# A change to a kernel

A Trainium2 kernel in Tile for eight cores. Each change is traced through the code before it is run; then its result is given, and at the end why.

## The inputs

From the reference program:

~~~python
kernel_name = 'mk_early_fusion_d1_tok_img768_r4_aaea8b'
~~~

The reference program's inputs, by name, type and shape, before any split over the cores:

~~~text
x: bfloat16 [8, 3, 96, 96]
txt: bfloat16 [8, 128, 192]
L0_tok_proj_w: bfloat16 [192, 768]
L0_tok_proj_b: bfloat16 [192]
L0_tok_pos_embed: bfloat16 [1, 36, 192]
L0_attn_e: bfloat16 [2, 512, 192]
L0_attn_p: bfloat16 [2, 512, 192]
L0_attn_ln_w: bfloat16 [192]
L0_attn_W_qk: bfloat16 [12, 192]
L0_attn_W_o: bfloat16 [192, 2304]
L0_attn_wte: bfloat16 [50257, 192]
L0_ffn_ln_w: bfloat16 [192]
L0_ffn_w_router: bfloat16 [192, 16]
L0_ffn_wi: bfloat16 [16, 192, 768]
L0_ffn_wo: bfloat16 [16, 768, 192]
~~~

## The kernel

This version passes the check below.

~~~python
import math
import concourse.bass as bass
from concourse import mybir
C8 = ("core_a", "core_b", "hbm")
BF = mybir.dt.bfloat16
F16 = mybir.dt.float16
F32 = mybir.dt.float32
ALU = mybir.AluOpType
ACTF = mybir.ActivationFunctionType
AX = mybir.AxisListType.X
E = 192
H = 12
NEXP = 16
V = 50257
NW = 9408
G8 = [list(range(8))]
EPS1, EPS2 = 1e-5, 1e-6
def input_shard_spec():
    return {
        "x": (C8, None, None, None),
        "txt": (C8, None, None),
        "L0_attn_W_o": (None, C8),
        "L0_attn_wte": (None, C8),
        "L0_ffn_wi": (C8, None, None),
        "L0_ffn_wo": (C8, None, None),
    }
def kernel(tc, ins, outs):
    nc = tc.nc
    out = outs[0]
    V_, A_, P_, T_, S_ = nc.vector, nc.scalar, nc.gpsimd, nc.tensor, nc.sync
    with tc.sbuf_pool(name="sb", bufs=1) as sb, tc.psum_pool(name="pw_", bufs=3) as pw_, tc.psum_pool(name="ps_", bufs=3) as ps_, tc.psum_pool(name="pa_", bufs=2) as pa_:
        ms = tc.manual_schedule(engines={mybir.EngineType.PE, mybir.EngineType.Pool})
        ms.__enter__()
        def st(shape, dt, name):
            return sb.tile(shape, dt, name=name)
        def ps(shape, dt, name, tag="w"):
            return {"w": pw_, "s": ps_, "a": pa_}[tag].tile(shape, dt, name=name, tag=tag)
        def warm(n):
            junk = ps([128, 480], F32, "junk", "s")
            for i in range(n):
                T_.matmul(junk[:], ones[:], wt[:, i * 480 : i * 480 + 480], start=True, stop=True)
        xs = st([48, 6, 96], BF, "xs")
        H_b = st([128, E], BF, "hb")
        rows = st([13, E], BF, "rows")
        rows_f = st([1, E], BF, "rows_f")
        pw = st([96, 2, 768], BF, "pw")
        wo_n = st([96, 2, 288], BF, "wo_n")
        pos = st([36, E], BF, "pos")
        pb = st([1, E], BF, "pb")
        rt = st([96, 2, NEXP], BF, "rt")
        lnf_row = st([128, E], BF, "lnf_row")
        def xload(q, c):
            q.dma_start(out=xs[16 * c : 16 * c + 16], in_=ins["x"][0, c].rearrange("(h q) w -> q h w", q=16))
        wte = ins["L0_attn_wte"][:].rearrange("r c -> (r c)")
        wt = st([128, NW], BF, "wt")
        wtv = wte[0 : 128 * NW].rearrange("(p f) -> p f", p=128)
        NWC = [0, 2400, 4800, 7200, NW]
        def wload(i):
            return S_.dma_start(out=wt[:, NWC[i] : NWC[i + 1]], in_=wtv[:, NWC[i] : NWC[i + 1]])
        xload(S_, 0)
        xload(A_, 1)
        xload(S_, 2)
        P_.dma_start(out=rows[0:12, :], in_=ins["L0_attn_W_qk"][:, :])
        A_.dma_start(out=pw[:], in_=ins["L0_tok_proj_w"][:].rearrange("(j p) d -> p j d", p=96))
        S_.dma_start(out=H_b[:], in_=ins["txt"][0])
        A_.preload_act_table_set("natural_log_exp_and_others")
        P_.dma_start(out=rows[12:13, :], in_=ins["L0_attn_ln_w"][:].unsqueeze(0))
        S_.dma_start(out=wo_n[:], in_=ins["L0_attn_W_o"][:].rearrange("(j p) d -> p j d", p=96))
        wload(0)
        ones = st([128, 128], BF, "ones")
        V_.memset(ones[:], 1.0)
        ident = st([128, 128], BF, "ident")
        P_.affine_select(ident[:], ones[:], pattern=[[-1, 128]], compare_op=ALU.is_equal, fill=0.0, base=0, channel_multiplier=1)
        epsc = st([128, 3], F32, "epsc")
        for i, v in enumerate((1e-10 / (1 + EPS1), 1e-5, 1e-11 / (1 + EPS2))):
            V_.memset(epsc[:, i : i + 1], v)
        zeros = st([128, 128], BF, "zeros")
        V_.memset(zeros[:], 0.0)
        mask = st([128, 128], BF, "mask")
        P_.affine_select(mask[:], zeros[:], pattern=[[-1, 128]], compare_op=ALU.is_ge, fill=-1e30, base=0, channel_multiplier=1)
        nreg = st([128, 2], F32, "nreg")
        P_.iota(nreg[:], pattern=[[36, 2]], base=1, channel_multiplier=1, allow_small_or_imprecise_dtypes=True)
        P_.dma_start(out=pos[:], in_=ins["L0_tok_pos_embed"][0])
        P_.dma_start(out=pb[:], in_=ins["L0_tok_proj_b"][:].unsqueeze(0))
        P_.dma_start(out=rows_f[:], in_=ins["L0_ffn_ln_w"][:].unsqueeze(0))
        P_.dma_start(out=rt[:], in_=ins["L0_ffn_w_router"][:].rearrange("(k p) e -> p k e", p=96))
        P_.dma_start(out=lnf_row[:], in_=ins["L0_ffn_ln_w"][:].partition_broadcast(128))
        cols = st([96, 2, 13], F32, "cols")
        w2 = st([96, 2, H], F32, "w2")
        lnAs = st([96, 2], F32, "lnAs")
        def small_rows():
            rps = ps([96, 2, 14], BF, "rps")
            for k in range(2):
                T_.transpose(rps[:, k, 0:13], rows[:, k * 96 : k * 96 + 96], ident[0:13, 0:13])
            V_.tensor_copy(cols[:], rps[:, :, 0:13])
            V_.tensor_mul(w2[:], cols[:, :, 0:H], cols[:, :, 12:13].to_broadcast([96, 2, H]))
            A_.activation(w2[:], w2[:], ACTF.Square, scale=float((1.0 / math.sqrt(E)) ** 0.5 * (1 + EPS1) ** -0.5))
            V_.tensor_scalar(lnAs[:], cols[:, :, 12], float((1 + EPS1) ** -0.5), None, ALU.mult)
        xhT = st([96, 2, 164], BF, "xhT")
        vT = st([96, 2, 164], BF, "vT")
        qw = st([96, 2, H, 164], BF, "qw")
        def stats(src, n, dst, name):
            s6 = st([128, 6], F32, "s6" + name)
            V_.bn_stats(s6[0:n], src)
            V_.bn_aggr(dst, s6[0:n])
        def layernorm1(c, n, src):
            mv = st([128, 2], F32, f"mv{c}")
            stats(src, n, mv[0:n], f"a{c}")
            rs = st([128, 1], F32, f"rs{c}")
            A_.activation(rs[0:n], mv[0:n, 1:2], ACTF.Ln, bias=epsc[0:n, 0:1])
            A_.activation(rs[0:n], rs[0:n], ACTF.Exp, scale=-0.5)
            xh = st([128, E], BF, f"xh{c}")
            V_.tensor_scalar(xh[0:n], src, mv[0:n, 0:1], rs[0:n], ALU.subtract, ALU.mult)
            xtp = ps([96, 2, 128], BF, "xtp")
            lo, hi = (36, 164) if c else (0, 36)
            for k in range(2):
                T_.transpose(xtp[:, k, 0:n], xh[0:n, k * 96 : k * 96 + 96], ident[0:n, 0:n])
            V_.tensor_copy(xhT[:, :, lo:hi], xtp[:, :, 0:n])
            return xtp
        def make_vT(c, n, xtp):
            lo, hi = (36, 164) if c else (0, 36)
            for k in range(2):
                A_.mul(vT[:, k, lo:hi], xtp[:, k, 0:n], lnAs[:, k : k + 1])
        def make_qw(lo, hi, hs):
            nh = hs.stop - hs.start
            V_.tensor_tensor(
                qw[:, :, hs, lo:hi],
                xhT[:, :, lo:hi].unsqueeze(2).to_broadcast([96, 2, nh, hi - lo]),
                w2[:, :, hs].unsqueeze(3).to_broadcast([96, 2, nh, hi - lo]),
                ALU.mult,
            )
        xp = st([48, 576], BF, "xp")
        xpv = xp[:].rearrange("p (w h v) -> p w h v", w=16, h=6)
        V_.tensor_copy(xpv[:, 0:10], xs[:].rearrange("p h (v w) -> p w h v", w=16)[:, 0:10])
        P_.tensor_copy(xpv[:, 10:16], xs[:].rearrange("p h (v w) -> p w h v", w=16)[:, 10:16])
        xT = st([96, 2, 4, 36], BF, "xT")
        xps = ps([96, 2, 4, 3, 12], F32, "xps")
        for hf in range(2):
            for th in range(3):
                T_.matmul(xps[:, hf, :, th, :].rearrange("p f c -> p c f"), xp[:, th * 192 + hf * 96 : th * 192 + hf * 96 + 96], ident[0:48, 0:48], start=True, stop=True)
        for hf in range(2):
            (V_.tensor_copy if hf else A_.copy)(
                xT[:, hf].rearrange("p d (c r) -> p d c r", r=3),
                xps[:, hf].rearrange("p f t c -> p (f t) c").rearrange("p (r d) c -> p d c r", d=4),
            )
        xtpB = layernorm1(1, 128, H_b[:])
        small_rows()
        make_vT(1, 128, xtpB)
        wop = ps([96, 3, E], BF, "wop")
        for m in range(3):
            for j in range(2):
                T_.transpose(wop[:, m, j * 96 : j * 96 + 96], wo_n[:, j, m * 96 : m * 96 + 96], ident[0:96, 0:96])
        wol = st([96, 3 * E], BF, "wol")
        A_.copy(wol[:, 0:288], wop[:].rearrange("p m d -> p (m d)")[:, 0:288])
        V_.tensor_copy(wol[:, 288:576], wop[:].rearrange("p m d -> p (m d)")[:, 288:576])
        A_.copy(wt[0:1, NWC[1] : NWC[1] + 1], wol[0:1, 0:1])
        woT = st([96, 8, 3 * E], BF, "woT")
        with tc.collective(replica_groups=G8, shared_outs=[woT[:]], sems=1) as cc:
            (recv,) = cc.sems
            inc = cc.remote_dma_broadcast_einops(woT[:], wol[:], remote_sem=recv, repeat="R p f -> S p R f")
            cc.wait_inc(recv, inc, acquire=[woT[:]])
        for i in range(1, 4):
            wload(i)
        wt2 = st([81, 24], BF, "wt2")
        S_.dma_start(out=wt2[:], in_=wte[128 * NW : V * 24].rearrange("(p f) -> p f", p=81))
        wi = st([96, 2, 2, 768], BF, "wi")
        S_.dma_start(out=wi[:], in_=ins["L0_ffn_wi"][:].rearrange("e (k p) f -> p e k f", p=96))
        wo = st([128, 2, 6, E], BF, "wo")
        S_.dma_start(out=wo[:], in_=ins["L0_ffn_wo"][:].rearrange("e (p f) d -> p e f d", p=128))
        woh = woT[:].rearrange("p r f -> p (r f)").rearrange("p (h k d) -> p h k d", h=H, k=2)
        projT = st([96, 8, E], BF, "projT")
        for g in range(2):
            pt = ps([96, 4, E], BF, "pt")
            for c in range(4):
                for j in range(2):
                    T_.transpose(pt[:, c, j * 96 : j * 96 + 96], pw[:, j, (4 * g + c) * 96 : (4 * g + c + 1) * 96], ident[0:96, 0:96])
            A_.copy(projT[:, 4 * g : 4 * g + 4, :], pt[:])
        hA = ps([36, E], F32, "hA", "a")
        T_.matmul(hA[:], ident[0:36, 0:36], pos[:], start=True, stop=False)
        T_.matmul(hA[:], ones[0:1, 0:36], pb[:], start=False, stop=False)
        for db in range(4):
            for hf in range(2):
                T_.matmul(hA[:], xT[:, hf, db, :], projT[:, db * 2 + hf, :], start=False, stop=(db == 3 and hf == 1))
        make_qw(36, 164, slice(0, 3))
        make_qw(36, 164, slice(3, 6))
        Hh = st([128, E], F32, "Hh")
        PB = st([128, H, 164], BF, "PB")
        nm = st([128, H], F32, "nm")
        lB = st([128, H], F32, "lB")
        rB = st([128, H], F32, "rB")
        sBs = {}
        def scoresB(g):
            sB = sBs[g] = ps([128, 3, 164], F32, "sB", "s")
            hs = slice(3 * g, 3 * g + 3)
            T_.matmul(sB[:, :, 36:164], ident[:], mask[:].unsqueeze(1).to_broadcast([128, 3, 128]), start=True, stop=False)
            for k in range(2):
                T_.matmul(sB[:, :, 36:164], xhT[:, k, 36:164], qw[:, k, hs, 36:164], start=False, stop=(k == 1))
        def scoresBA(g):
            sB = sBs[g]
            hs = slice(3 * g, 3 * g + 3)
            for k in range(2):
                T_.matmul(sB[:, :, 0:36], xhT[:, k, 36:164], qw[:, k, hs, 0:36], start=(k == 0), stop=(k == 1))
            V_.tensor_reduce(nm[:, hs], sB[:], axis=AX, op=ALU.max, negate=True)
            for i in range(3):
                h = 3 * g + i
                A_.activation(PB[:, h, :], sB[:, i, :], ACTF.Exp, bias=nm[:, h : h + 1], accum_out=lB[:, h : h + 1])
            V_.reciprocal(rB[:, hs], lB[:, hs])
            for i in range(3):
                h = 3 * g + i
                V_.tensor_scalar(PB[:, h, :], PB[:, h, :], rB[:, h : h + 1], None, ALU.mult)
        def scoresA():
            sA = ps([36, H, 36], F32, "sA")
            for k in range(2):
                T_.matmul(sA[:], xhT[:, k, 0:36], qw[:, k, :, 0:36], start=(k == 0), stop=False)
            T_.matmul(sA[:], ident[0:36, 0:36], mask[0:36, 0:36].unsqueeze(1).to_broadcast([36, H, 36]), start=False, stop=True)
            mA = st([36, H], F32, "mA")
            V_.tensor_reduce(mA[:], sA[:], axis=AX, op=ALU.max)
            tA = st([36, H, 36], F32, "tA")
            V_.tensor_tensor(tA[:], sA[:], mA[:].unsqueeze(2).to_broadcast([36, H, 36]), ALU.subtract)
            PA = st([36, H, 36], BF, "PA")
            A_.activation(PA[:], tA[:], ACTF.Exp)
            lA = st([36, H], F32, "lA")
            V_.tensor_reduce(lA[:], PA[:], axis=AX, op=ALU.add)
            V_.reciprocal(lA[:], lA[:])
            PAn = st([36, H, 36], BF, "PAn")
            P_.tensor_tensor(PAn[:], PA[:], lA[:].unsqueeze(2).to_broadcast([36, H, 36]), ALU.mult)
            return PAn
        U = [st([36, H, E], BF, "UA"), st([128, H, E], BF, "UB")]
        def makeU(c, g):
            n, lo, hi = ((36, 0, 36), (128, 36, 164))[c]
            up = ps([128, 2, E], F32, "up")
            for k in range(2):
                T_.matmul(up[0:n], vT[:, k, lo:hi], woh[:, 2 * g : 2 * g + 2, k, :], start=(k == 0), stop=(k == 1))
            (V_.tensor_copy, A_.copy)[g % 2](U[c][:, 2 * g : 2 * g + 2, :], up[0:n])
        wacc = ps([128, 20, 24], F32, "wacc", "a")
        def wte_sum(i0, i1):
            for i in range(i0, i1):
                a, b = i * 480, min(NW, i * 480 + 480)
                T_.matmul(wacc[:].rearrange("p a b -> p (a b)")[:, 0 : b - a], ones[:], wt[:, a:b], start=(i == 0), stop=False)
        scoresB(0)
        scoresB(1)
        make_vT(0, 36, layernorm1(0, 36, hA[:]))
        A_.copy(Hh[0:36, :], hA[:])
        make_qw(0, 36, slice(0, 6))
        make_qw(0, 36, slice(6, 12))
        make_qw(36, 164, slice(6, 9))
        make_qw(36, 164, slice(9, 12))
        scoresBA(0)
        scoresBA(1)
        scoresB(2)
        scoresBA(2)
        PAn = scoresA()
        wte_sum(0, 5)
        for g in range(3):
            makeU(1, g)
        scoresB(3)
        scoresBA(3)
        for g in range(3, 6):
            makeU(1, g)
        wte_sum(5, 10)
        PTA = st([36, H, 164], BF, "PTA")
        PTB = st([128, H, 128], BF, "PTB")
        def transP(g):
            hs = slice(3 * g, 3 * g + 3)
            ptb = ps([128, 3, 128], BF, "ptb", "s")
            for i in range(3):
                T_.transpose(ptb[:, i, :], PB[:, 3 * g + i, 36:164], ident[:])
            pta = ps([36, 3, 164], BF, "pta", "s")
            for i in range(3):
                T_.transpose(pta[:, i, 36:164], PB[:, 3 * g + i, 0:36], ident[:])
            for i in range(3):
                T_.transpose(pta[:, i, 0:36], PAn[:, 3 * g + i, :], ident[0:36, 0:36])
            V_.tensor_copy(PTB[:, hs, :], ptb[:])
            A_.copy(PTA[:, hs, :], pta[:])
        aAB = ps([128, 2, E], F32, "aAB", "a")
        def attend(g):
            for h in range(3 * g, 3 * g + 3):
                T_.matmul(aAB[:, 1, :], PTB[:, h, :], U[1][:, h, :], start=(h == 0), stop=False)
            for h in range(3 * g, 3 * g + 3):
                T_.matmul(aAB[:, 1, :], PTA[:, h, 36:164], U[0][:, h, :], start=False, stop=False)
            for h in range(3 * g, 3 * g + 3):
                T_.matmul(aAB[0:36, 0, :], PTA[:, h, 0:36], U[0][:, h, :], start=False, stop=False)
        for g in range(3):
            makeU(0, g)
        transP(0)
        for g in range(3, 6):
            makeU(0, g)
        transP(1)
        wte_sum(10, 20)
        T_.matmul(wacc[:, 0, :], ones[0:81, :], wt2[:], start=False, stop=True)
        tri = st([128, 128], BF, "tri")
        P_.affine_select(tri[:], ones[:], pattern=[[1, 128]], compare_op=ALU.is_ge, fill=0.0, base=0, channel_multiplier=-1)
        iota = st([128, 1024], F16, "iota")
        P_.iota(iota[:], pattern=[[1, 1024]], base=0, channel_multiplier=0, allow_small_or_imprecise_dtypes=True)
        tab = st([1, 8, 2], F16, "tab")
        P_.iota(tab[:], pattern=[[64, 8], [512, 2]], base=-1, channel_multiplier=0, allow_small_or_imprecise_dtypes=True)
        thr = st([128, 2, 8, 2], F32, "thr")
        P_.iota(thr[:], pattern=[[0, 2], [64, 8], [512, 2]], base=64, channel_multiplier=0, allow_small_or_imprecise_dtypes=True)
        onesh = st([1, 128], F16, "onesh")
        P_.memset(onesh[:], 1.0)
        identh = st([128, 128], F16, "identh")
        P_.tensor_copy(identh[:], ident[:])
        jrow = st([1, 64], BF, "jrow")
        P_.iota(jrow[:].rearrange("o (a c) -> o a c", a=16), pattern=[[1, 16], [16, 4]], base=0, channel_multiplier=0, allow_small_or_imprecise_dtypes=True)
        iR = st([64, 16], F32, "iR")
        P_.iota(iR[:], pattern=[[64, 16]], base=0, channel_multiplier=0, allow_small_or_imprecise_dtypes=True)
        sel = st([128, 2, 2, 82], BF, "sel")
        P_.memset(sel[:], 1.0)
        for c, off in ((0, 0), (1, 36)):
            P_.affine_select(sel[:, c], sel[:, c], pattern=[[-1, 2], [-2, 82]], compare_op=ALU.is_equal, fill=0.0, base=off, channel_multiplier=1)
        mv = st([128, 2, 2], F32, "mvb")
        P_.memset(mv[:], 1.0)
        hc = st([128, 2, E], BF, "hc")
        P_.memset(hc[:, 0, :], 0.0)
        V_.reciprocal(nreg[:], nreg[:])
        jps = ps([64, 1], F32, "jps")
        T_.matmul(jps[:], jrow[:], ones[0:1, 0:1], start=True, stop=True)
        jv = st([64, 16], F32, "jv")
        V_.tensor_scalar(jv[:], iR[:], jps[:, 0:1], None, ALU.add)
        lfp = ps([96, 2], F32, "lfp")
        for k in range(2):
            T_.matmul(lfp[:, k : k + 1], rows_f[:, k * 96 : k * 96 + 96], ones[0:1, 0:1], start=True, stop=True)
        lnF_ = st([96, 2], F32, "lnF")
        V_.tensor_copy(lnF_[:], lfp[:])
        lnF = [lnF_[:, k : k + 1] for k in range(2)]
        rts = st([96, 2, NEXP], BF, "rts")
        for k in range(2):
            V_.tensor_scalar(rts[:, k, :], rt[:, k, :], lnF[k], None, ALU.mult)
        lnFs = st([96, 2], F32, "lnFs")
        V_.tensor_scalar(lnFs[:], lnF_[:], float((1 + EPS2) ** -0.5), None, ALU.mult)
        V_.tensor_scalar(lnf_row[:], lnf_row[:], float((1 + EPS2) ** -0.5), None, ALU.mult)
        av = st([128, 24], F32, "av")
        V_.tensor_reduce(av[:], wacc[:].rearrange("p a b -> p b a"), axis=AX, op=ALU.add)
        avb = st([128, 24], BF, "avb")
        V_.tensor_scalar(avb[:], av[:], -1.0 / V, None, ALU.mult)
        avg = st([128, 8, 24], BF, "avg")
        with tc.collective(replica_groups=G8, shared_outs=[avg[:]], sems=1) as cc:
            (recv,) = cc.sems
            inc = cc.remote_dma_broadcast_einops(avg[:], avb[:], remote_sem=recv, repeat="R p f -> S p R f")
            cc.wait_inc(recv, inc, acquire=[avg[:]])
        attend(0)
        transP(2)
        attend(1)
        transP(3)
        attend(2)
        avp = ps([96, 2], F32, "avp")
        for k in range(2):
            T_.matmul(avp[:, k : k + 1], avg[0:1].rearrange("p r f -> p (r f)")[:, k * 96 : k * 96 + 96], ones[0:1, 0:1], start=True, stop=True)
        avc = st([96, 2], BF, "avc")
        V_.tensor_copy(avc[:], avp[:])
        crp = ps([1, 2, E], F32, "crp")
        for g in range(6):
            for k in range(2):
                T_.matmul(crp[:], avc[:, k : k + 1], woh[:, 2 * g : 2 * g + 2, k, :], start=(g == 0 and k == 0), stop=(g == 5 and k == 1))
        cr = st([1, 2, E], BF, "cr")
        V_.tensor_copy(cr[:], crp[:])
        attend(3)
        for i in range(2):
            T_.matmul(aAB[0:36, 0, :], ones[0:1, 0:36], cr[:, i, :], start=False, stop=False)
        for i in range(2):
            T_.matmul(aAB[:, 1, :], ones[0:1, :], cr[:, i, :], start=False, stop=(i == 1))
        h2 = st([128, 2, E], F32, "h2")
        for c, n, src in ((1, 128, H_b[:]), (0, 36, Hh[0:36, :])):
            V_.scalar_tensor_tensor(h2[0:n, c, :], aAB[0:n, c, :], nreg[0:n, c : c + 1], src, ALU.mult, ALU.add)
            stats(h2[0:n, c, :], n, mv[0:n, c, :], f"b{c}")
            V_.tensor_scalar(hc[0:n, c, :], h2[0:n, c, :], mv[0:n, c, 0:1], None, ALU.subtract)
        warm(7)
        rr = st([128, 2, 2], F32, "rr")
        for i in range(2):
            A_.activation(rr[:, i, :], mv[:, :, 1], ACTF.Ln, bias=epsc[:, i + 1 : i + 2])
        A_.activation(rr[:], rr[:], ACTF.Exp, scale=-0.5)
        nzp = ps([96, 2, 256], BF, "nzp")
        nzT = st([96, 2, 256], BF, "nzT")
        for k in range(2):
            for c in (1, 0):
                T_.transpose(nzp[:, k, c * 128 : c * 128 + 128], hc[:, c, k * 96 : k * 96 + 96], ident[:])
            (V_.tensor_copy, A_.copy)[k](nzT[:, k, :], nzp[:, k, :])
        warm(1)
        lg = ps([128, 2, NEXP], F32, "lg")
        for c in range(2):
            for k in range(2):
                T_.matmul(lg[:, c, :], nzT[:, k, c * 128 : c * 128 + 128], rts[:, k, :], start=(k == 0), stop=(k == 1))
        warm(1)
        mx = st([128, 2], F32, "mx")
        V_.tensor_reduce(mx[:], lg[:], axis=AX, op=ALU.max)
        mxb = mx[:].unsqueeze(2).to_broadcast([128, 2, NEXP])
        oh = st([128, 2, NEXP], BF, "oh")
        V_.tensor_tensor(oh[:], lg[:], mxb, ALU.is_equal)
        ls = st([128, 2, NEXP], F32, "ls")
        V_.tensor_tensor(ls[:], lg[:], mxb, ALU.subtract)
        p = st([128, 2], F32, "p")
        for c in range(2):
            A_.activation(ls[:, c, :], ls[:, c, :], ACTF.Exp, scale=rr[:, 1, c : c + 1], accum_out=p[:, c : c + 1])
        V_.reciprocal(p[:], p[:])
        sc = st([128, 2], F32, "sc")
        V_.tensor_mul(sc[:], p[:], rr[:, 1, :])
        prp = ps([128, 2, NEXP], F32, "prp")
        tabr = tab[:].rearrange("o a b -> o (a b)")
        T_.matmul(prp[:], onesh[:], tabr.unsqueeze(1).to_broadcast([1, 2, NEXP]), start=True, stop=False)
        T_.matmul(prp[:, 0, :], tri[0:36, :], oh[0:36, 0, :], start=False, stop=False)
        T_.matmul(prp[:, 1, :], ones[0:36, :], oh[0:36, 0, :], start=False, stop=False)
        T_.matmul(prp[:, 1, :], tri[:], oh[:, 1, :], start=False, stop=True)
        warm(3)
        g_ = st([128, 2, NEXP], F32, "g_")
        V_.tensor_tensor(g_[:], prp[:], thr[:].rearrange("p c a b -> p c (a b)"), ALU.is_ge)
        V_.scalar_tensor_tensor(g_[:], g_[:], 4096.0, prp[:], ALU.mult, ALU.add)
        V_.tensor_tensor(g_[:], g_[:], oh[:], ALU.mult)
        slot = st([128, 2], F32, "slot")
        V_.tensor_reduce(slot[:], g_[:], axis=AX, op=ALU.add)
        D = [st([36, 1024], BF, "DA"), st([128, 1024], BF, "DB")]
        xd = st([96, 2, 8, 2, 64], BF, "xd")
        xr = st([96, 2, 8, 2, 64], BF, "xr")
        for e in range(2):
            for c, n in ((1, 128), (0, 36)):
                V_.tensor_scalar(D[c][:, e * 512 : e * 512 + 512], iota[0:n, e * 512 : e * 512 + 512], slot[0:n, c : c + 1], sc[0:n, c : c + 1], ALU.is_equal, ALU.mult)
            for k in range(2):
                xdp = ps([96, 8, 64], F32, "xdp", "s")
                T_.matmul(xdp[:], hc[:, 1, k * 96 : k * 96 + 96], D[1][:, e * 512 : e * 512 + 512], start=True, stop=False)
                T_.matmul(xdp[:], hc[0:36, 0, k * 96 : k * 96 + 96], D[0][:, e * 512 : e * 512 + 512], start=False, stop=True)
                if k:
                    A_.mul(xd[:, e, :, k, :], xdp[:], lnFs[:, k : k + 1])
                else:
                    V_.tensor_scalar(xd[:, e, :, k, :], xdp[:], lnFs[:, k : k + 1], None, ALU.mult)
            with tc.collective(replica_groups=G8, shared_outs=[xr[:, e]], sems=1) as cc:
                (recv,) = cc.sems
                inc = cc.remote_dma_broadcast_einops(
                    xr[:, e].rearrange("p r k j -> p r (k j)"), xd[:, e].rearrange("p r k j -> p r (k j)"), remote_sem=recv, rearrange="R p S f -> S p R f"
                )
                cc.wait_inc(recv, inc, acquire=[xr[:, e]])
        warm(5)
        slh = st([128, 2], F16, "slh")
        V_.tensor_copy(slh[:], slot[:])
        slp = ps([64, 164], F32, "slp")
        for c, n, lo, hi in ((0, 36, 0, 36), (1, 128, 36, 164)):
            T_.matmul(slp[:, lo:hi], slh[0:n, c : c + 1].to_broadcast([n, 64]), identh[0:n, 0:n], start=True, stop=True)
        sls = st([64, 164], F16, "sls")
        V_.tensor_copy(sls[:], slp[:])
        DT = st([64, 16, 164], BF, "DT")
        for r in range(16):
            V_.tensor_scalar(DT[:, r, :], sls[:], jv[:, r : r + 1], None, ALU.is_equal)
        pu = st([128, 2], F32, "pu")
        V_.scalar_tensor_tensor(pu[:], slot[:], 2048.0, sc[:], ALU.is_gt, ALU.mult)
        base = st([128, 2, 2, E], BF, "base")
        for c, n in ((0, 36), (1, 128)):
            u = st([128, E], F32, f"u{c}")
            P_.tensor_mul(u[0:n], hc[0:n, c, :], lnf_row[0:n])
            V_.scalar_tensor_tensor(u[0:n], u[0:n], pu[0:n, c : c + 1], h2[0:n, c, :], ALU.mult, ALU.add)
            zz = st([128, E], F32, f"zz{c}")
            V_.tensor_scalar(zz[0:n], h2[0:n, c, :], mv[0:n, c, 0:1], rr[0:n, 0, c : c + 1], ALU.subtract, ALU.mult)
            P_.tensor_add(u[0:n], u[0:n], zz[0:n])
            P_.tensor_copy(base[0:n, c, 0, :], u[0:n])
            P_.tensor_sub(base[0:n, c, 1, :], u[0:n], base[0:n, c, 0, :])
        cp = ps([82, 2, E], F32, "cp", "a")
        hT = st([128, 2, 6, 4, 8, 16], BF, "hT")
        rsend = st([128, 2, 4, E], BF, "rsend")
        ret = st([64, 2, 8, E], BF, "ret")
        for e in range(2):
            for f in range(6):
                hp = ps([128, 8, 64], F32, "hp", "s")
                for k in range(2):
                    T_.matmul(hp[:], wi[:, e, k, f:768:6], xr[:, e, :, k, :], start=(k == 0), stop=(k == 1))
                o = hT[:, e, f].rearrange("p q b c -> p b q c")
                i_ = hp[:].rearrange("p b (q c) -> p b q c", q=4)
                if f % 2:
                    V_.tensor_scalar(o, i_, 0.0, None, ALU.max)
                else:
                    A_.activation(o, i_, ACTF.Relu)
            for q in range(4):
                yp = ps([128, E], F32, "yp")
                for f in range(6):
                    T_.matmul(yp[:], hT[:, e, f, q], wo[:, e, f, :], start=(f == 0), stop=(f == 5))
                if q % 2:
                    V_.tensor_copy(rsend[:, e, q, :], yp[:])
                else:
                    A_.copy(rsend[:, e, q, :], yp[:])
            with tc.collective(replica_groups=G8, shared_outs=[ret[:, e]], sems=1) as cc:
                (recv,) = cc.sems
                inc = cc.remote_dma_broadcast_einops(
                    ret[:, e], rsend[:, e], remote_sem=recv, rearrange="R (S a) b c -> S (a b) R c"
                )
                cc.wait_inc(recv, inc, acquire=[ret[:, e]])
        for par in range(2):
            i = 0
            for lh in range(2):
                for c, n in ((0, 36), (1, 128)):
                    T_.matmul(cp[:, par, :], sel[0:n, c, par, :], base[0:n, c, lh, :], start=(i == 0 and par == 0), stop=False)
                    i += 1
        dtv = DT[:].rearrange("p r (i c) -> p r c i", c=2)
        for e in range(2):
            for par in range(2):
                for r in range(8):
                    T_.matmul(cp[:, par, :], DT[:, 8 * e + r, par : 164 : 2], ret[:, e, r, :], start=False, stop=(e == 1 and r == 7 and par == 1))
        fin = st([82, 2, E], BF, "fin")
        A_.copy(fin[:, 0, :], cp[:, 0, :])
        V_.tensor_copy(fin[:, 1, :], cp[:, 1, :])
        gF = st([82, 8, 2 * E], BF, "gF")
        with tc.collective(replica_groups=G8, shared_outs=[gF[:]], sems=1) as cc:
            (recv,) = cc.sems
            inc = cc.remote_dma_broadcast_einops(gF[:], fin[:].rearrange("p c d -> p (c d)"), remote_sem=recv, repeat="R p f -> S p R f")
            cc.wait_inc(recv, inc, acquire=[gF[:]])
        ov = out.rearrange("b (i c) e -> i b (c e)", c=2)
        S_.dma_start(out=ov[:, 0:4], in_=gF[:, 0:4])
        A_.dma_start(out=ov[:, 4:8], in_=gF[:, 4:8])
        ms.__exit__(None, None, None)
~~~

## The check

Each version is built for the chip and then run in the instruction-level simulator with its race detector on. The run must end, and the outputs must be finite and agree with the reference within bounds. A version can fail by a data race, a semaphore race, a deadlock, NaN or inf, wrong values, a read of memory that it has not written, or a refusal by the build. The simulator fills memory that was never written with NaN and refuses most reads of bytes that still belong to an earlier tile. Tile gives a tile its slot at its first write; tiles of one tag take their slots in the order in which the code first writes them, while other ready work may be reordered; a deadlock over slots is found when the kernel is built. The race detector takes semaphore waits and drains, with what follows from them, as order. Queue order serves between TensorE's matmuls and transposes, except in the row-tile case below; on another engine it does not order a compute instruction's write after an earlier compute instruction's read, whatever the distance. It also counts as data races, when nothing orders them, two engines on one PSUM bank and 32-partition quadrant, reads included; two matmuls from different row tiles of one tiling mode into one bank and quadrant; and two Pool instructions in which different Q7 cores both read or both write the same 16 partitions, the cores being counted from each operand's start partition. A wait on an engine's compute instruction covers its earlier compute instructions. Most reads of SBUF or PSUM bytes last written under another tensor's name are refused, padding included.

## Change 1, to the kernel above

~~~diff
--- before.py
+++ after.py
@@ -29,7 +29,7 @@
     out = outs[0]
     V_, A_, P_, T_, S_ = nc.vector, nc.scalar, nc.gpsimd, nc.tensor, nc.sync
     with tc.sbuf_pool(name="sb", bufs=1) as sb, tc.psum_pool(name="pw_", bufs=3) as pw_, tc.psum_pool(name="ps_", bufs=3) as ps_, tc.psum_pool(name="pa_", bufs=2) as pa_:
-        ms = tc.manual_schedule(engines={mybir.EngineType.PE, mybir.EngineType.Pool})
+        ms = tc.manual_schedule()
         ms.__enter__()
         def st(shape, dt, name):
             return sb.tile(shape, dt, name=name)
@@ -80,6 +80,7 @@
         P_.affine_select(mask[:], zeros[:], pattern=[[-1, 128]], compare_op=ALU.is_ge, fill=-1e30, base=0, channel_multiplier=1)
         nreg = st([128, 2], F32, "nreg")
         P_.iota(nreg[:], pattern=[[36, 2]], base=1, channel_multiplier=1, allow_small_or_imprecise_dtypes=True)
+        V_.reciprocal(nreg[:], nreg[:])
         P_.dma_start(out=pos[:], in_=ins["L0_tok_pos_embed"][0])
         P_.dma_start(out=pb[:], in_=ins["L0_tok_proj_b"][:].unsqueeze(0))
         P_.dma_start(out=rows_f[:], in_=ins["L0_ffn_ln_w"][:].unsqueeze(0))
@@ -88,11 +89,13 @@
         cols = st([96, 2, 13], F32, "cols")
         w2 = st([96, 2, H], F32, "w2")
         lnAs = st([96, 2], F32, "lnAs")
-        def small_rows():
-            rps = ps([96, 2, 14], BF, "rps")
-            for k in range(2):
-                T_.transpose(rps[:, k, 0:13], rows[:, k * 96 : k * 96 + 96], ident[0:13, 0:13])
-            V_.tensor_copy(cols[:], rps[:, :, 0:13])
+        def small_rows(part):
+            if part == 0:
+                rps = small_rows.t = ps([96, 2, 14], BF, "rps")
+                for k in range(2):
+                    T_.transpose(rps[:, k, 0:13], rows[:, k * 96 : k * 96 + 96], ident[0:13, 0:13])
+                return
+            V_.tensor_copy(cols[:], small_rows.t[:, :, 0:13])
             V_.tensor_mul(w2[:], cols[:, :, 0:H], cols[:, :, 12:13].to_broadcast([96, 2, H]))
             A_.activation(w2[:], w2[:], ACTF.Square, scale=float((1.0 / math.sqrt(E)) ** 0.5 * (1 + EPS1) ** -0.5))
             V_.tensor_scalar(lnAs[:], cols[:, :, 12], float((1 + EPS1) ** -0.5), None, ALU.mult)
@@ -103,27 +106,35 @@
             s6 = st([128, 6], F32, "s6" + name)
             V_.bn_stats(s6[0:n], src)
             V_.bn_aggr(dst, s6[0:n])
-        def layernorm1(c, n, src):
+        ln = {}
+        def ln_stats(c, n, src):
             mv = st([128, 2], F32, f"mv{c}")
             stats(src, n, mv[0:n], f"a{c}")
             rs = st([128, 1], F32, f"rs{c}")
             A_.activation(rs[0:n], mv[0:n, 1:2], ACTF.Ln, bias=epsc[0:n, 0:1])
             A_.activation(rs[0:n], rs[0:n], ACTF.Exp, scale=-0.5)
-            xh = st([128, E], BF, f"xh{c}")
+            ln[c] = (mv, rs)
+        def ln_norm(c, n, src):
+            mv, rs = ln[c]
+            xh = ln[c] = st([128, E], BF, f"xh{c}")
             V_.tensor_scalar(xh[0:n], src, mv[0:n, 0:1], rs[0:n], ALU.subtract, ALU.mult)
+        def ln_trans(c, n):
+            xh = ln[c]
             xtp = ps([96, 2, 128], BF, "xtp")
+            for k in range(2):
+                T_.transpose(xtp[:, k, 0:n], xh[0:n, k * 96 : k * 96 + 96], ident[0:n, 0:n])
+            ln[c] = xtp
+        def ln_evac(c, n):
             lo, hi = (36, 164) if c else (0, 36)
-            for k in range(2):
-                T_.transpose(xtp[:, k, 0:n], xh[0:n, k * 96 : k * 96 + 96], ident[0:n, 0:n])
-            V_.tensor_copy(xhT[:, :, lo:hi], xtp[:, :, 0:n])
-            return xtp
-        def make_vT(c, n, xtp):
+            V_.tensor_copy(xhT[:, :, lo:hi], ln[c][:, :, 0:n])
+        def make_vT(c, n):
+            xtp = ln[c]
             lo, hi = (36, 164) if c else (0, 36)
             for k in range(2):
                 A_.mul(vT[:, k, lo:hi], xtp[:, k, 0:n], lnAs[:, k : k + 1])
-        def make_qw(lo, hi, hs):
+        def make_qw(lo, hi, hs, eng=V_):
             nh = hs.stop - hs.start
-            V_.tensor_tensor(
+            eng.tensor_tensor(
                 qw[:, :, hs, lo:hi],
                 xhT[:, :, lo:hi].unsqueeze(2).to_broadcast([96, 2, nh, hi - lo]),
                 w2[:, :, hs].unsqueeze(3).to_broadcast([96, 2, nh, hi - lo]),
@@ -131,8 +142,8 @@
             )
         xp = st([48, 576], BF, "xp")
         xpv = xp[:].rearrange("p (w h v) -> p w h v", w=16, h=6)
-        V_.tensor_copy(xpv[:, 0:10], xs[:].rearrange("p h (v w) -> p w h v", w=16)[:, 0:10])
-        P_.tensor_copy(xpv[:, 10:16], xs[:].rearrange("p h (v w) -> p w h v", w=16)[:, 10:16])
+        V_.tensor_copy(xpv[:], xs[:].rearrange("p h (v w) -> p w h v", w=16))
+        small_rows(0)
         xT = st([96, 2, 4, 36], BF, "xT")
         xps = ps([96, 2, 4, 3, 12], F32, "xps")
         for hf in range(2):
@@ -143,16 +154,40 @@
                 xT[:, hf].rearrange("p d (c r) -> p d c r", r=3),
                 xps[:, hf].rearrange("p f t c -> p (f t) c").rearrange("p (r d) c -> p d c r", d=4),
             )
-        xtpB = layernorm1(1, 128, H_b[:])
-        small_rows()
-        make_vT(1, 128, xtpB)
+        projT = st([96, 8, E], BF, "projT")
+        pjs = []
+        def projtrans(g):
+            pt = ps([96, 4, E], BF, "pt")
+            for c in range(4):
+                for j in range(2):
+                    T_.transpose(pt[:, c, j * 96 : j * 96 + 96], pw[:, j, (4 * g + c) * 96 : (4 * g + c + 1) * 96], ident[0:96, 0:96])
+            pjs.append(pt)
+        projtrans(0)
+        ln_stats(1, 128, H_b[:])
+        small_rows(1)
+        A_.copy(projT[:, 0:4, :], pjs[0][:])
+        projtrans(1)
+        ln_norm(1, 128, H_b[:])
+        ln_trans(1, 128)
+        A_.copy(projT[:, 4:6, :], pjs[1][:, 0:2, :])
+        V_.tensor_copy(projT[:, 6:8, :], pjs[1][:, 2:4, :])
         wop = ps([96, 3, E], BF, "wop")
         for m in range(3):
             for j in range(2):
                 T_.transpose(wop[:, m, j * 96 : j * 96 + 96], wo_n[:, j, m * 96 : m * 96 + 96], ident[0:96, 0:96])
+        hA = ps([36, E], F32, "hA", "a")
+        T_.matmul(hA[:], ident[0:36, 0:36], pos[:], start=True, stop=False)
+        T_.matmul(hA[:], ones[0:1, 0:36], pb[:], start=False, stop=False)
+        for db in range(4):
+            for hf in range(2):
+                T_.matmul(hA[:], xT[:, hf, db, :], projT[:, db * 2 + hf, :], start=False, stop=(db == 3 and hf == 1))
         wol = st([96, 3 * E], BF, "wol")
-        A_.copy(wol[:, 0:288], wop[:].rearrange("p m d -> p (m d)")[:, 0:288])
-        V_.tensor_copy(wol[:, 288:576], wop[:].rearrange("p m d -> p (m d)")[:, 288:576])
+        A_.copy(wol[:, 0:384], wop[:].rearrange("p m d -> p (m d)")[:, 0:384])
+        ln_evac(1, 128)
+        V_.tensor_copy(wol[:, 384:576], wop[:].rearrange("p m d -> p (m d)")[:, 384:576])
+        make_qw(36, 164, slice(0, 3))
+        ln_stats(0, 36, hA[:])
+        make_vT(1, 128)
         A_.copy(wt[0:1, NWC[1] : NWC[1] + 1], wol[0:1, 0:1])
         woT = st([96, 8, 3 * E], BF, "woT")
         with tc.collective(replica_groups=G8, shared_outs=[woT[:]], sems=1) as cc:
@@ -168,22 +203,12 @@
         wo = st([128, 2, 6, E], BF, "wo")
         S_.dma_start(out=wo[:], in_=ins["L0_ffn_wo"][:].rearrange("e (p f) d -> p e f d", p=128))
         woh = woT[:].rearrange("p r f -> p (r f)").rearrange("p (h k d) -> p h k d", h=H, k=2)
-        projT = st([96, 8, E], BF, "projT")
-        for g in range(2):
-            pt = ps([96, 4, E], BF, "pt")
-            for c in range(4):
-                for j in range(2):
-                    T_.transpose(pt[:, c, j * 96 : j * 96 + 96], pw[:, j, (4 * g + c) * 96 : (4 * g + c + 1) * 96], ident[0:96, 0:96])
-            A_.copy(projT[:, 4 * g : 4 * g + 4, :], pt[:])
-        hA = ps([36, E], F32, "hA", "a")
-        T_.matmul(hA[:], ident[0:36, 0:36], pos[:], start=True, stop=False)
-        T_.matmul(hA[:], ones[0:1, 0:36], pb[:], start=False, stop=False)
-        for db in range(4):
-            for hf in range(2):
-                T_.matmul(hA[:], xT[:, hf, db, :], projT[:, db * 2 + hf, :], start=False, stop=(db == 3 and hf == 1))
-        make_qw(36, 164, slice(0, 3))
+        make_qw(36, 164, slice(6, 9), P_)
+        make_qw(36, 164, slice(9, 12), P_)
         make_qw(36, 164, slice(3, 6))
+        ln_norm(0, 36, hA[:])
         Hh = st([128, E], F32, "Hh")
+        A_.copy(Hh[0:36, :], hA[:])
         PB = st([128, H, 164], BF, "PB")
         nm = st([128, H], F32, "nm")
         lB = st([128, H], F32, "lB")
@@ -196,72 +221,61 @@
             for k in range(2):
                 T_.matmul(sB[:, :, 36:164], xhT[:, k, 36:164], qw[:, k, hs, 36:164], start=False, stop=(k == 1))
         def scoresBA(g):
-            sB = sBs[g]
             hs = slice(3 * g, 3 * g + 3)
             for k in range(2):
-                T_.matmul(sB[:, :, 0:36], xhT[:, k, 36:164], qw[:, k, hs, 0:36], start=(k == 0), stop=(k == 1))
-            V_.tensor_reduce(nm[:, hs], sB[:], axis=AX, op=ALU.max, negate=True)
+                T_.matmul(sBs[g][:, :, 0:36], xhT[:, k, 36:164], qw[:, k, hs, 0:36], start=(k == 0), stop=(k == 1))
+        def maxB(g):
+            hs = slice(3 * g, 3 * g + 3)
+            V_.tensor_reduce(nm[:, hs], sBs[g][:], axis=AX, op=ALU.max, negate=True)
+        def expB(g):
             for i in range(3):
                 h = 3 * g + i
-                A_.activation(PB[:, h, :], sB[:, i, :], ACTF.Exp, bias=nm[:, h : h + 1], accum_out=lB[:, h : h + 1])
+                A_.activation(PB[:, h, :], sBs[g][:, i, :], ACTF.Exp, bias=nm[:, h : h + 1], accum_out=lB[:, h : h + 1])
+        def normB(g):
+            hs = slice(3 * g, 3 * g + 3)
             V_.reciprocal(rB[:, hs], lB[:, hs])
             for i in range(3):
                 h = 3 * g + i
-                V_.tensor_scalar(PB[:, h, :], PB[:, h, :], rB[:, h : h + 1], None, ALU.mult)
+                (P_ if i == 2 else V_).tensor_scalar(PB[:, h, :], PB[:, h, :], rB[:, h : h + 1], None, ALU.mult)
+        PA = st([36, H, 36], BF, "PA")
+        PAn = st([36, H, 36], BF, "PAn")
+        mA = st([36, H], F32, "mA")
+        tA = st([36, H, 36], F32, "tA")
+        lA = st([36, H], F32, "lA")
+        sA_ = []
         def scoresA():
             sA = ps([36, H, 36], F32, "sA")
-            for k in range(2):
-                T_.matmul(sA[:], xhT[:, k, 0:36], qw[:, k, :, 0:36], start=(k == 0), stop=False)
-            T_.matmul(sA[:], ident[0:36, 0:36], mask[0:36, 0:36].unsqueeze(1).to_broadcast([36, H, 36]), start=False, stop=True)
-            mA = st([36, H], F32, "mA")
-            V_.tensor_reduce(mA[:], sA[:], axis=AX, op=ALU.max)
-            tA = st([36, H, 36], F32, "tA")
-            V_.tensor_tensor(tA[:], sA[:], mA[:].unsqueeze(2).to_broadcast([36, H, 36]), ALU.subtract)
-            PA = st([36, H, 36], BF, "PA")
+            sA_.append(sA)
+            T_.matmul(sA[:], ident[0:36, 0:36], mask[0:36, 0:36].unsqueeze(1).to_broadcast([36, H, 36]), start=True, stop=False)
+            for k in range(2):
+                T_.matmul(sA[:], xhT[:, k, 0:36], qw[:, k, :, 0:36], start=False, stop=(k == 1))
+        def softA0():
+            V_.tensor_reduce(mA[:], sA_[0][:], axis=AX, op=ALU.max)
+            V_.tensor_tensor(tA[:], sA_[0][:], mA[:].unsqueeze(2).to_broadcast([36, H, 36]), ALU.subtract)
             A_.activation(PA[:], tA[:], ACTF.Exp)
-            lA = st([36, H], F32, "lA")
+        def softA1():
             V_.tensor_reduce(lA[:], PA[:], axis=AX, op=ALU.add)
             V_.reciprocal(lA[:], lA[:])
-            PAn = st([36, H, 36], BF, "PAn")
             P_.tensor_tensor(PAn[:], PA[:], lA[:].unsqueeze(2).to_broadcast([36, H, 36]), ALU.mult)
-            return PAn
         U = [st([36, H, E], BF, "UA"), st([128, H, E], BF, "UB")]
+        ups = {}
         def makeU(c, g):
             n, lo, hi = ((36, 0, 36), (128, 36, 164))[c]
-            up = ps([128, 2, E], F32, "up")
+            up = ups[c, g] = ps([128, 2, E], F32, "up")
             for k in range(2):
                 T_.matmul(up[0:n], vT[:, k, lo:hi], woh[:, 2 * g : 2 * g + 2, k, :], start=(k == 0), stop=(k == 1))
-            (V_.tensor_copy, A_.copy)[g % 2](U[c][:, 2 * g : 2 * g + 2, :], up[0:n])
+        def evU(c, g, act):
+            n = (36, 128)[c]
+            (A_.copy if act else V_.tensor_copy)(U[c][:, 2 * g : 2 * g + 2, :], ups[c, g][0:n])
         wacc = ps([128, 20, 24], F32, "wacc", "a")
         def wte_sum(i0, i1):
             for i in range(i0, i1):
                 a, b = i * 480, min(NW, i * 480 + 480)
                 T_.matmul(wacc[:].rearrange("p a b -> p (a b)")[:, 0 : b - a], ones[:], wt[:, a:b], start=(i == 0), stop=False)
-        scoresB(0)
-        scoresB(1)
-        make_vT(0, 36, layernorm1(0, 36, hA[:]))
-        A_.copy(Hh[0:36, :], hA[:])
-        make_qw(0, 36, slice(0, 6))
-        make_qw(0, 36, slice(6, 12))
-        make_qw(36, 164, slice(6, 9))
-        make_qw(36, 164, slice(9, 12))
-        scoresBA(0)
-        scoresBA(1)
-        scoresB(2)
-        scoresBA(2)
-        PAn = scoresA()
-        wte_sum(0, 5)
-        for g in range(3):
-            makeU(1, g)
-        scoresB(3)
-        scoresBA(3)
-        for g in range(3, 6):
-            makeU(1, g)
-        wte_sum(5, 10)
         PTA = st([36, H, 164], BF, "PTA")
         PTB = st([128, H, 128], BF, "PTB")
+        pts = {}
         def transP(g):
-            hs = slice(3 * g, 3 * g + 3)
             ptb = ps([128, 3, 128], BF, "ptb", "s")
             for i in range(3):
                 T_.transpose(ptb[:, i, :], PB[:, 3 * g + i, 36:164], ident[:])
@@ -270,8 +284,11 @@
                 T_.transpose(pta[:, i, 36:164], PB[:, 3 * g + i, 0:36], ident[:])
             for i in range(3):
                 T_.transpose(pta[:, i, 0:36], PAn[:, 3 * g + i, :], ident[0:36, 0:36])
-            V_.tensor_copy(PTB[:, hs, :], ptb[:])
-            A_.copy(PTA[:, hs, :], pta[:])
+            pts[g] = (ptb, pta)
+        def evP(g):
+            hs = slice(3 * g, 3 * g + 3)
+            V_.tensor_copy(PTB[:, hs, :], pts[g][0][:])
+            A_.copy(PTA[:, hs, :], pts[g][1][:])
         aAB = ps([128, 2, E], F32, "aAB", "a")
         def attend(g):
             for h in range(3 * g, 3 * g + 3):
@@ -280,14 +297,65 @@
                 T_.matmul(aAB[:, 1, :], PTA[:, h, 36:164], U[0][:, h, :], start=False, stop=False)
             for h in range(3 * g, 3 * g + 3):
                 T_.matmul(aAB[0:36, 0, :], PTA[:, h, 0:36], U[0][:, h, :], start=False, stop=False)
-        for g in range(3):
-            makeU(0, g)
+        scoresB(0)
+        scoresB(1)
+        scoresB(2)
+        ln_trans(0, 36)
+        ln_evac(0, 36)
+        make_vT(0, 36)
+        make_qw(0, 36, slice(0, 6))
+        scoresBA(0)
+        scoresBA(1)
+        make_qw(0, 36, slice(6, 12))
+        scoresBA(2)
+        scoresA()
+        wte_sum(0, 5)
+        maxB(0)
+        expB(0)
+        maxB(1)
+        expB(1)
+        makeU(1, 0)
+        makeU(1, 1)
+        maxB(2)
+        evU(1, 0, False)
+        softA0()
+        expB(2)
+        evU(1, 1, True)
+        normB(0)
+        makeU(1, 2)
+        scoresB(3)
+        scoresBA(3)
+        makeU(1, 3)
+        maxB(3)
+        normB(1)
+        softA1()
+        expB(3)
+        evU(1, 2, False)
+        evU(1, 3, True)
+        makeU(1, 4)
+        makeU(1, 5)
+        makeU(0, 0)
+        evU(1, 4, True)
+        evU(1, 5, False)
+        normB(2)
+        evU(0, 0, True)
+        makeU(0, 1)
         transP(0)
-        for g in range(3, 6):
-            makeU(0, g)
+        evP(0)
+        normB(3)
+        evU(0, 1, False)
+        makeU(0, 2)
+        makeU(0, 3)
+        evU(0, 2, True)
+        evU(0, 3, False)
         transP(1)
-        wte_sum(10, 20)
+        evP(1)
+        wte_sum(5, 20)
         T_.matmul(wacc[:, 0, :], ones[0:81, :], wt2[:], start=False, stop=True)
+        makeU(0, 4)
+        makeU(0, 5)
+        evU(0, 4, True)
+        evU(0, 5, False)
         tri = st([128, 128], BF, "tri")
         P_.affine_select(tri[:], ones[:], pattern=[[1, 128]], compare_op=ALU.is_ge, fill=0.0, base=0, channel_multiplier=-1)
         iota = st([128, 1024], F16, "iota")
@@ -312,7 +380,6 @@
         P_.memset(mv[:], 1.0)
         hc = st([128, 2, E], BF, "hc")
         P_.memset(hc[:, 0, :], 0.0)
-        V_.reciprocal(nreg[:], nreg[:])
         jps = ps([64, 1], F32, "jps")
         T_.matmul(jps[:], jrow[:], ones[0:1, 0:1], start=True, stop=True)
         jv = st([64, 16], F32, "jv")
@@ -328,7 +395,7 @@
             V_.tensor_scalar(rts[:, k, :], rt[:, k, :], lnF[k], None, ALU.mult)
         lnFs = st([96, 2], F32, "lnFs")
         V_.tensor_scalar(lnFs[:], lnF_[:], float((1 + EPS2) ** -0.5), None, ALU.mult)
-        V_.tensor_scalar(lnf_row[:], lnf_row[:], float((1 + EPS2) ** -0.5), None, ALU.mult)
+        P_.tensor_scalar(lnf_row[:], lnf_row[:], float((1 + EPS2) ** -0.5), None, ALU.mult)
         av = st([128, 24], F32, "av")
         V_.tensor_reduce(av[:], wacc[:].rearrange("p a b -> p b a"), axis=AX, op=ALU.add)
         avb = st([128, 24], BF, "avb")
@@ -340,8 +407,10 @@
             cc.wait_inc(recv, inc, acquire=[avg[:]])
         attend(0)
         transP(2)
+        evP(2)
         attend(1)
         transP(3)
+        evP(3)
         attend(2)
         avp = ps([96, 2], F32, "avp")
         for k in range(2):
@@ -360,15 +429,12 @@
         for i in range(2):
             T_.matmul(aAB[:, 1, :], ones[0:1, :], cr[:, i, :], start=False, stop=(i == 1))
         h2 = st([128, 2, E], F32, "h2")
+        warm(4)
         for c, n, src in ((1, 128, H_b[:]), (0, 36, Hh[0:36, :])):
             V_.scalar_tensor_tensor(h2[0:n, c, :], aAB[0:n, c, :], nreg[0:n, c : c + 1], src, ALU.mult, ALU.add)
             stats(h2[0:n, c, :], n, mv[0:n, c, :], f"b{c}")
             V_.tensor_scalar(hc[0:n, c, :], h2[0:n, c, :], mv[0:n, c, 0:1], None, ALU.subtract)
-        warm(7)
         rr = st([128, 2, 2], F32, "rr")
-        for i in range(2):
-            A_.activation(rr[:, i, :], mv[:, :, 1], ACTF.Ln, bias=epsc[:, i + 1 : i + 2])
-        A_.activation(rr[:], rr[:], ACTF.Exp, scale=-0.5)
         nzp = ps([96, 2, 256], BF, "nzp")
         nzT = st([96, 2, 256], BF, "nzT")
         for k in range(2):
@@ -376,6 +442,9 @@
                 T_.transpose(nzp[:, k, c * 128 : c * 128 + 128], hc[:, c, k * 96 : k * 96 + 96], ident[:])
             (V_.tensor_copy, A_.copy)[k](nzT[:, k, :], nzp[:, k, :])
         warm(1)
+        for i in range(2):
+            A_.activation(rr[:, i, :], mv[:, :, 1], ACTF.Ln, bias=epsc[:, i + 1 : i + 2])
+        A_.activation(rr[:], rr[:], ACTF.Exp, scale=-0.5)
         lg = ps([128, 2, NEXP], F32, "lg")
         for c in range(2):
             for k in range(2):
@@ -391,9 +460,6 @@
         p = st([128, 2], F32, "p")
         for c in range(2):
             A_.activation(ls[:, c, :], ls[:, c, :], ACTF.Exp, scale=rr[:, 1, c : c + 1], accum_out=p[:, c : c + 1])
-        V_.reciprocal(p[:], p[:])
-        sc = st([128, 2], F32, "sc")
-        V_.tensor_mul(sc[:], p[:], rr[:, 1, :])
         prp = ps([128, 2, NEXP], F32, "prp")
         tabr = tab[:].rearrange("o a b -> o (a b)")
         T_.matmul(prp[:], onesh[:], tabr.unsqueeze(1).to_broadcast([1, 2, NEXP]), start=True, stop=False)
@@ -407,12 +473,16 @@
         V_.tensor_tensor(g_[:], g_[:], oh[:], ALU.mult)
         slot = st([128, 2], F32, "slot")
         V_.tensor_reduce(slot[:], g_[:], axis=AX, op=ALU.add)
+        V_.reciprocal(p[:], p[:])
+        sc = st([128, 2], F32, "sc")
+        V_.tensor_mul(sc[:], p[:], rr[:, 1, :])
         D = [st([36, 1024], BF, "DA"), st([128, 1024], BF, "DB")]
         xd = st([96, 2, 8, 2, 64], BF, "xd")
         xr = st([96, 2, 8, 2, 64], BF, "xr")
         for e in range(2):
             for c, n in ((1, 128), (0, 36)):
                 V_.tensor_scalar(D[c][:, e * 512 : e * 512 + 512], iota[0:n, e * 512 : e * 512 + 512], slot[0:n, c : c + 1], sc[0:n, c : c + 1], ALU.is_equal, ALU.mult)
+        for e in range(2):
             for k in range(2):
                 xdp = ps([96, 8, 64], F32, "xdp", "s")
                 T_.matmul(xdp[:], hc[:, 1, k * 96 : k * 96 + 96], D[1][:, e * 512 : e * 512 + 512], start=True, stop=False)
@@ -421,35 +491,43 @@
                     A_.mul(xd[:, e, :, k, :], xdp[:], lnFs[:, k : k + 1])
                 else:
                     V_.tensor_scalar(xd[:, e, :, k, :], xdp[:], lnFs[:, k : k + 1], None, ALU.mult)
+        recvs = []
+        for e in range(2):
             with tc.collective(replica_groups=G8, shared_outs=[xr[:, e]], sems=1) as cc:
                 (recv,) = cc.sems
                 inc = cc.remote_dma_broadcast_einops(
                     xr[:, e].rearrange("p r k j -> p r (k j)"), xd[:, e].rearrange("p r k j -> p r (k j)"), remote_sem=recv, rearrange="R p S f -> S p R f"
                 )
                 cc.wait_inc(recv, inc, acquire=[xr[:, e]])
-        warm(5)
         slh = st([128, 2], F16, "slh")
         V_.tensor_copy(slh[:], slot[:])
         slp = ps([64, 164], F32, "slp")
         for c, n, lo, hi in ((0, 36, 0, 36), (1, 128, 36, 164)):
             T_.matmul(slp[:, lo:hi], slh[0:n, c : c + 1].to_broadcast([n, 64]), identh[0:n, 0:n], start=True, stop=True)
+        warm(5)
         sls = st([64, 164], F16, "sls")
         V_.tensor_copy(sls[:], slp[:])
         DT = st([64, 16, 164], BF, "DT")
-        for r in range(16):
-            V_.tensor_scalar(DT[:, r, :], sls[:], jv[:, r : r + 1], None, ALU.is_equal)
+        def makeDT(r0, r1):
+            for r in range(r0, r1):
+                V_.tensor_scalar(DT[:, r, :], sls[:], jv[:, r : r + 1], None, ALU.is_equal)
         pu = st([128, 2], F32, "pu")
         V_.scalar_tensor_tensor(pu[:], slot[:], 2048.0, sc[:], ALU.is_gt, ALU.mult)
+        s1 = st([128, 2], F32, "s1")
+        V_.tensor_scalar(s1[:], rr[:, 0, :], 1.0, None, ALU.add)
+        b1 = st([128, 2], F32, "b1")
+        V_.scalar_tensor_tensor(b1[:], mv[:, :, 0], -1.0, rr[:, 0, :], ALU.mult, ALU.mult)
         base = st([128, 2, 2, E], BF, "base")
         for c, n in ((0, 36), (1, 128)):
             u = st([128, E], F32, f"u{c}")
+            zz = st([128, E], F32, f"zz{c}")
+            A_.activation(zz[0:n], h2[0:n, c, :], ACTF.Identity, bias=b1[0:n, c : c + 1], scale=s1[0:n, c : c + 1])
             P_.tensor_mul(u[0:n], hc[0:n, c, :], lnf_row[0:n])
-            V_.scalar_tensor_tensor(u[0:n], u[0:n], pu[0:n, c : c + 1], h2[0:n, c, :], ALU.mult, ALU.add)
-            zz = st([128, E], F32, f"zz{c}")
-            V_.tensor_scalar(zz[0:n], h2[0:n, c, :], mv[0:n, c, 0:1], rr[0:n, 0, c : c + 1], ALU.subtract, ALU.mult)
+            P_.tensor_scalar(u[0:n], u[0:n], pu[0:n, c : c + 1], None, ALU.mult)
             P_.tensor_add(u[0:n], u[0:n], zz[0:n])
             P_.tensor_copy(base[0:n, c, 0, :], u[0:n])
             P_.tensor_sub(base[0:n, c, 1, :], u[0:n], base[0:n, c, 0, :])
+        makeDT(0, 8)
         cp = ps([82, 2, E], F32, "cp", "a")
         hT = st([128, 2, 6, 4, 8, 16], BF, "hT")
         rsend = st([128, 2, 4, E], BF, "rsend")
@@ -465,6 +543,7 @@
                     V_.tensor_scalar(o, i_, 0.0, None, ALU.max)
                 else:
                     A_.activation(o, i_, ACTF.Relu)
+        for e in range(2):
             for q in range(4):
                 yp = ps([128, E], F32, "yp")
                 for f in range(6):
@@ -479,6 +558,8 @@
                     ret[:, e], rsend[:, e], remote_sem=recv, rearrange="R (S a) b c -> S (a b) R c"
                 )
                 cc.wait_inc(recv, inc, acquire=[ret[:, e]])
+            if e == 0:
+                makeDT(8, 16)
         for par in range(2):
             i = 0
             for lh in range(2):
~~~

### Trace

1. Hunks in order.
 - `tc.manual_schedule()`: the engine set goes from PE and Pool to the default.
 - `V_.reciprocal(nreg[:], nreg[:])` moves up to just after the iota.
 - `small_rows` splits into part 0 (PE, `rps`, tag w) and part 1 (readers).
 - `layernorm1` splits into `ln_stats`, `ln_norm`, `ln_trans`, `ln_evac`; `make_qw` takes an engine.
 - `xp` is copied whole on Vector; `projT`, `hA`, `wol` and `make_vT` are reordered, with the `wol` split moved to 384.
 - Heads 6 to 11 of `qw` columns 36:164 go to Pool.
 - The scores, softmax, U and P stages split into write and evacuate halves (tags s, w); `PB` head `i == 2` is normalised on Pool; `scoresA` puts the mask first.
 - `lnf_row` scaling goes to Pool; `warm` counts and places change; `rr`, `p` and `sc` move.
 - Both `xd` halves precede both sends; `DT` is split; `zz` becomes an Identity activation with new `s1`, `b1`; both `hp` loops precede the `yp` loops.

2. Does program order on every engine allow a slot cycle? With all engines in written order, a data dependency points backwards in the text, so a cycle needs a tile whose slot is released only by a later line. Tag w, three slots: `rps`(0), `xps`(1), `pt0`(2). `pt1` takes `xps`'s slot, read by the `xT` copies above. `xtp1` takes `rps`'s, whose reader `V_.tensor_copy(cols[:], small_rows.t...)` is in `small_rows(1)`, called above. `wop` needs `pt0`, released by `A_.copy(projT[:, 0:4, :], pjs[0][:])` above. The early part has no forward release.

3. Tag w, middle. `xtp0` takes `pt1`'s slot; both `pt1` copies precede it. `sA` takes `wop`'s, read by both `wol` copies earlier. up(1,0) takes `xtp1`'s, whose last reader `make_vT(1, 128)` is earlier. up(1,1) takes `xtp0`'s, read by `ln_evac(0, 36)` and `make_vT(0, 36)` earlier. up(1,2) takes up(1,0)'s: evU(1,0) stands before `makeU(1, 2)`. up(1,3) takes `sA`'s: `softA0()` stands before `makeU(1, 3)`. For up(1,4), evU(1,1) is done; for up(1,5) and up(0,0), evU(1,2) and evU(1,3), both just above them; for up(0,1), evU(1,4); for up(0,2), evU(1,5); for up(0,3), evU(0,0); for up(0,4) and up(0,5), evU(0,1) and evU(0,2). All are earlier.

4. Tag w, tail. `jps`, `lfp`, `avp` follow evU(0,3), (0,4), (0,5). `crp` follows `jv`, `nzp` follows `lnF_`, `lg` follows `avc`, `prp` follows `cr`, `slp` follows `nzT`, and the first `yp` follows the `ls` and `oh` reads of `lg`. Every `yp` is copied in its own trip.

5. Tag s: sB0, sB1, sB2 fill three slots. sB3 needs expB(0), written before `makeU(1, 0)`. ptb0 and pta0 need expB(1) and expB(2), both above `transP(0)`. ptb1 needs expB(3), and pta1 needs ptb0, read in `evP(0)`; both are earlier. ptb2/pta2 follow evP(0) and evP(1); ptb3/pta3 follow evP(1) and `evP(2)`. `junk` has no reader; each `xdp` and `hp` is evacuated in its own trip.

6. Tag a, two slots: `hA`, `wacc`, `aAB`, `cp`. `aAB` is first written in `attend(0)`, after `ln_norm(0, 36, hA[:])` and `A_.copy(Hh[0:36, :], hA[:])`. `cp` needs `wacc`, read by the `av` reduce. The slot question closes without a cycle.

7. Is any split half dropped or run before its data? evU calls: (1,0) to (1,5) and (0,0) to (0,5), each once and after its makeU. maxB, expB, normB, evP: 0 to 3 each. `wte_sum(0, 5)` plus `wte_sum(5, 20)` covers 20 pieces, then `wt2` stops. `qw` columns 36:164 are written for 0:3, 6:9, 9:12, 3:6, all before `scoresB(0)`; columns 0:36 heads 0:6 precede scoresBA(0) and (1), and 6:12 precedes scoresBA(2). `ln[1]` is (mv, rs), then `xh1`, then `xtp`; ln_norm(1), ln_trans(1), ln_evac(1) run in that order, and case 0 does likewise. `PAn` is written in `softA1()` before `transP(0)`.

8. Do the accumulation bits survive? `scoresBA` starts with `start=(k == 0)` after scoresB of the same tile has finished. By the Trainium skill's PSUM page, `first_mm` clears bits of the bank, not data, so columns 36:164 keep their sums and k=1 adds on 0:36. sB is 3·164·4 = 1968 B, inside a 2 KiB bank. In `scoresA` the mask now opens the group with `start=True` over the full [36, 12, 36], and k=0, 1 add. Masked entries stay near -1e30 and exponentiate to 0; unmasked entries receive 0 first. Values hold.

9. Are the Pool moves legal? make_qw on Pool reads `xhT` and `w2` and writes `qw`, all SBUF. normB on Pool uses `PB` and `rB`, SBUF; `lnf_row`, `u` and `pu` are SBUF too. No PSUM operand reaches Pool. All operands start at partition 0, so core k serves the same 16 partitions in each instruction and no two cores meet. `u` is written by tensor_mul, tensor_scalar and tensor_add in place with matching partitions, and dependencies through named tiles are tracked.

10. Shared-bank reads: `pt1` is read by A on 4:6 and by V on 6:8 of one bank, 2·192·4 = 1536 B; likewise `wop` by A and V. These are two engines on one bank and quadrant. The tiles are tracked per bank, and any two engines on one bank within a tensor are serialised; manual scheduling fixes the order on each queue, and no line removes those waits. The nzp copies have the same form. No unordered pair is found.

11. The tail arithmetic. Old: u = hc·lnf·pu + h2 + (h2 − mean)·rr. New: `s1` = rr + 1, `b1` = (mean·−1)·rr, zz = h2·s1 + b1 = h2 + (h2 − mean)·rr; u = hc·lnf·pu + zz. Equal up to fp32 rounding. `s1` and `b1` read all 128 rows of `mv` and `rr`; rows 36 and up of column 0 come from `P_.memset(mv[:], 1.0)`, so they are finite. By the Trainium skill's ScalarE page, scale and bias may be [P,1] pointers, and identity is filler in every table set. h2 is read only on 0:n.

12. Other moves. nreg holds 1 to 164 before its reciprocal, so no division by zero, and its only later reader is h2. `sc` is made after `slot` and before D, which reads it. `rr` follows `mv` and precedes the `ls` exponentials. warm(4) reads `wt` up to column 1920, long loaded. `hT` has an e axis, so both hp loops fit. DT rows 0:8 and 8:16 are both written before the final `cp` matmuls. `xd` has an e axis, so sending both halves later overwrites nothing.

13. Collectives: do the waits stay paired? Each context keeps one recv and one wait_inc, and every core issues them in the same order: woT, avg, xr 0, xr 1, ret 0, ret 1, gF. makeDT(8,16) uses Vector only, and its inputs precede the send. Within each collective, no core waits for a peer action placed after that peer's own `wait_inc`. SBUF grows by `s1` and `b1` alone.

14. Weighing: no fault is found. The riskiest access is up(1,2) in up(1,0)'s slot under full program order, closed by `evU(1, 0, False)` standing before `makeU(1, 2)`; next is the split read of `pt1`, closed by bank tracking. What remains is the default of `manual_schedule()`, which is not printed. The forecast is that the version passes.

Verdict before the run: it passes the check (chance of passing: 80 in 100).

### Result

The version passed the check.

## Why change 1 passed

A near version read memory that it had not written, or went out of bounds:

~~~text
concourse.bass_interp.WorkerFailure: Worker process crashed during simulation: 1 (exit code 1), 2 (exit code 1), 3 (exit code 1), 4 (exit code 1), 5 (exit code 1), 6 (exit code 1), 8 (exit code 1)
Worker 1 raised RuntimeError: Attempt to read data for sbuf tensor vT_155 (id: 27) accessed memory that's uninitialized
(The other workers' errors are in this exception's `raised`, and on stderr.)
~~~

From that version to this one:

~~~diff
--- before.py
+++ after.py
@@ -298,6 +298,4 @@
             for h in range(3 * g, 3 * g + 3):
                 T_.matmul(aAB[0:36, 0, :], PTA[:, h, 0:36], U[0][:, h, :], start=False, stop=False)
-        for g in range(3):
-            makeU(0, g)
         scoresB(0)
         scoresB(1)
~~~

The easiest place to break was the order between `makeU(0, g)` and the only writer of the columns it reads. `makeU(0, g)` multiplies with `vT[:, k, 0:36]`, and only `make_vT(0, 36)` writes those columns; `make_vT(1, 128)` writes 36:164. Before the change `make_vT(0, 36, layernorm1(0, 36, hA[:]))` stood well above the loop `makeU(0, g)`. The change moves `ln_trans(0, 36)`, `ln_evac(0, 36)` and `make_vT(0, 36)` below the definition of `attend`, so the loop cannot stay where it was.

The near version kept `for g in range(3):` / `makeU(0, g)` just before `scoresB(0)`, ahead of `ln_trans(0, 36)`, `ln_evac(0, 36)` and `make_vT(0, 36)`. Its run stopped on an uninitialized read of `vT_155`. The message names the tile, not the columns; they are 0:36, since the only lines that differ read those, and `make_vT(1, 128)` above them writes only 36:164. In the passing version the loop is gone, and `makeU(0, 0)` is called only after `make_vT(0, 36)`.

The rule comes from the code's order and the message: a read traced before any write has no producer to wait for. Slots also hold: each reused PSUM slot's last reader is earlier in the text, for example `evU(1, 0, False)` before `makeU(1, 2)`.

On a chip. No chip run of this version is shown, and a pass in the simulator leaves that open.

The trace in hindsight. The forecast was right. Steps 2 to 6 decided it, by matching each reused slot with an earlier last reader; the recounts of the w, s and a tags hold, as do 1968 B, 1536 B and column 1920. In step 10 the ranges 4:6 and 6:8 are the columns of `projT`, and those read from `pt1` are 0:2 and 2:4. Step 7 asked whether any half ran "before its data" and checked `qw`, `PAn` and `ln`, but never who writes `vT` columns 0:36 before `makeU(0, 0)`, the risk the near run exposed; step 14 named up(1,2) as riskiest instead. Step 2's full program order rests on the default of `manual_schedule()`, which is not printed; the pass shows this build completes and the simulator finds no race, so the bank-order doubt of step 10 closes for the checker only.

To carry over. When a change splits stages and moves their calls, find for each moved or leftover matmul the line that writes exactly the columns it reads, and check that this line comes earlier in the code.
